# Re-timed software pipeline of the linear-attention output and routing phase: the split of the gated activations and all later stages run one trip later, on all five engines

A Trainium2 kernel in raw Bass, reviewed for correctness before it was run.

## The reference

~~~python
import numpy as np
import jax
import jax.numpy as jnp
def _softmax(x, axis=-1):
    return jax.nn.softmax(x, axis=axis)
def _gelu(x):
    return jax.nn.gelu(x, approximate=True)
def _silu(x):
    return jax.nn.silu(x)
def _sigmoid(x):
    return jax.nn.sigmoid(x)
def _layernorm(x, axis=-1, eps=1e-05):
    m = jnp.mean(x, axis=axis, keepdims=True)
    v = jnp.var(x, axis=axis, keepdims=True)
    return (x - m) / jnp.sqrt(v + eps)
def _scatter_add(tgt, idx, src, axis=0):
    return tgt.at[idx].add(src)
def _segment_sum(src, seg, n):
    return jax.ops.segment_sum(src, seg, n)
kernel_name = 'mk_seq_postln_d2_jaxref_r4_42e2cf'
def setup_inputs(seed: int=0):
    np.random.seed(seed)
    _w = jnp.asarray
    def _L0_attn_setup():
        import jax, jax.numpy as jnp
        import numpy as np
        DIM = 512
        N_HEADS = 32
        N_KV_HEADS = 8
        ROPE_THETA = 10000.0
        def _rope(x, theta):
            B, N, H, D = x.shape
            freq = theta ** (-(jnp.arange(D // 2, dtype=jnp.float32) * (2.0 / D)))
            phase = jnp.arange(N, dtype=jnp.float32)[:, None] * freq[None, :]
            c = jnp.cos(phase)[None, :, None, :]
            s = jnp.sin(phase)[None, :, None, :]
            x0, x1 = (x[..., 0::2], x[..., 1::2])
            return jnp.stack([x0 * c - x1 * s, x0 * s + x1 * c], axis=-1).reshape(B, N, H, D)
        key = jax.random.key(seed)
        k0, k1, k2, k3, k4 = jax.random.split(key, 5)
        B, N = (2, 256)
        kv_dim = DIM // (N_HEADS // N_KV_HEADS)
        return {'x': jax.random.normal(k0, (B, N, DIM), jnp.float32), 'wq': jax.random.normal(k1, (DIM, DIM), jnp.float32) * 0.02, 'wk': jax.random.normal(k2, (DIM, kv_dim), jnp.float32) * 0.02, 'wv': jax.random.normal(k3, (DIM, kv_dim), jnp.float32) * 0.02, 'wo': jax.random.normal(k4, (DIM, DIM), jnp.float32) * 0.02}
    _L0_attn_in = _L0_attn_setup()
    def _L0_ffn_setup():
        import jax, jax.numpy as jnp
        import numpy as np
        EPS = 1e-06
        Q_B = 128.0
        def layer_norm(x):
            mean = jnp.mean(x, axis=-1, keepdims=True)
            var = jnp.var(x, axis=-1, keepdims=True)
            return (x - mean) / jnp.sqrt(var + EPS)
        def absmax_quant(x):
            gamma = jnp.max(jnp.abs(x), axis=-1, keepdims=True)
            x_hat = jnp.clip(x * Q_B / gamma, -Q_B + EPS, Q_B - EPS)
            return x_hat * gamma / Q_B
        def ternarize_weights(w):
            gamma = jnp.mean(jnp.abs(w))
            return jnp.sign(jnp.round(w / (gamma + EPS))) * gamma
        def bitlinear(x, w):
            xn = layer_norm(x)
            x_hat = xn + jax.lax.stop_gradient(absmax_quant(xn) - xn)
            w_hat = w + jax.lax.stop_gradient(ternarize_weights(w) - w)
            return jnp.einsum('bsd,od->bso', x_hat, w_hat)
        key = jax.random.key(seed)
        k1, k2, k3 = jax.random.split(key, 3)
        B, S, D = (4, 512, 512)
        x = jax.random.normal(k1, (B, S, D), dtype=jnp.float32)
        w_fc = jax.random.normal(k2, (4 * D, D), dtype=jnp.float32) / np.sqrt(D)
        w_proj = jax.random.normal(k3, (D, 4 * D), dtype=jnp.float32) / np.sqrt(4 * D)
        return {'x': x, 'w_fc': w_fc, 'w_proj': w_proj}
    _L0_ffn_in = _L0_ffn_setup()
    def _L1_attn_setup():
        import jax, jax.numpy as jnp
        import numpy as np
        B, N, E = (4, 1024, 512)
        H_DIM = 512
        HEADS = 16
        DH = H_DIM // HEADS
        LN_EPS = 1e-05
        def _heads(t):
            b, n, _ = t.shape
            return t.reshape(b, n, HEADS, DH).transpose(0, 2, 1, 3)
        def _layernorm(x, g, b):
            mu = jnp.mean(x, axis=-1, keepdims=True)
            var = jnp.mean(jnp.square(x - mu), axis=-1, keepdims=True)
            return (x - mu) * jax.lax.rsqrt(var + LN_EPS) * g + b
        key = jax.random.key(seed)
        ks = jax.random.split(key, 10)
        s = 1.0 / np.sqrt(E)
        so = 1.0 / np.sqrt(H_DIM)
        return {'x': jax.random.normal(ks[0], (B, N, E), jnp.float32), 'Wqk': jax.random.normal(ks[1], (E, H_DIM), jnp.float32) * s, 'bqk': jnp.zeros((H_DIM,), jnp.float32), 'Wv': jax.random.normal(ks[2], (E, H_DIM), jnp.float32) * s, 'bv': jnp.zeros((H_DIM,), jnp.float32), 'Wu': jax.random.normal(ks[3], (E, H_DIM), jnp.float32) * s, 'bu': jnp.zeros((H_DIM,), jnp.float32), 'Wo': jax.random.normal(ks[4], (H_DIM, E), jnp.float32) * so, 'bo': jnp.zeros((E,), jnp.float32), 'ln_g': jnp.ones((H_DIM,), jnp.float32), 'ln_b': jnp.zeros((H_DIM,), jnp.float32)}
    _L1_attn_in = _L1_attn_setup()
    def _L1_ffn_setup():
        import jax, jax.numpy as jnp
        import numpy as np
        H = 512
        I = 352
        E = 16
        K = 2
        SI = I * 2
        def _swiglu(gu, inter):
            g, u = (gu[..., :inter], gu[..., inter:])
            return jax.nn.silu(g) * u
        key = jax.random.key(seed)
        ks = jax.random.split(key, 6)
        s = 0.02
        hidden_states = jax.random.normal(ks[0], (1, 256, H), dtype=jnp.float32)
        gate_w = jax.random.normal(ks[1], (E, H), dtype=jnp.float32) * s
        w_gate_up = jax.random.normal(ks[2], (E, H, 2 * I), dtype=jnp.float32) * s
        w_down = jax.random.normal(ks[3], (E, I, H), dtype=jnp.float32) * s
        shared_gate_up = jax.random.normal(ks[4], (H, 2 * SI), dtype=jnp.float32) * s
        shared_down = jax.random.normal(ks[5], (SI, H), dtype=jnp.float32) * s
        return {'hidden_states': hidden_states, 'gate_w': gate_w, 'w_gate_up': w_gate_up, 'w_down': w_down, 'shared_gate_up': shared_gate_up, 'shared_down': shared_down}
    _L1_ffn_in = _L1_ffn_setup()
    _d = {'L0_attn_x': _L0_attn_in['x'], 'L0_attn_wq': _L0_attn_in['wq'], 'L0_attn_wk': _L0_attn_in['wk'], 'L0_attn_wv': _L0_attn_in['wv'], 'L0_attn_wo': _L0_attn_in['wo'], 'L0_ffn_w_fc': _L0_ffn_in['w_fc'], 'L0_ffn_w_proj': _L0_ffn_in['w_proj'], 'L1_attn_Wqk': _L1_attn_in['Wqk'], 'L1_attn_bqk': _L1_attn_in['bqk'], 'L1_attn_Wv': _L1_attn_in['Wv'], 'L1_attn_bv': _L1_attn_in['bv'], 'L1_attn_Wu': _L1_attn_in['Wu'], 'L1_attn_bu': _L1_attn_in['bu'], 'L1_attn_Wo': _L1_attn_in['Wo'], 'L1_attn_bo': _L1_attn_in['bo'], 'L1_attn_ln_g': _L1_attn_in['ln_g'], 'L1_attn_ln_b': _L1_attn_in['ln_b'], 'L1_ffn_gate_w': _L1_ffn_in['gate_w'], 'L1_ffn_w_gate_up': _L1_ffn_in['w_gate_up'], 'L1_ffn_w_down': _L1_ffn_in['w_down'], 'L1_ffn_shared_gate_up': _L1_ffn_in['shared_gate_up'], 'L1_ffn_shared_down': _L1_ffn_in['shared_down']}
    _x0 = _d['L0_attn_x']
    _d['L0_attn_x'] = jax.random.normal(jax.random.fold_in(jax.random.key(seed), 1), (2, 1024, 512), dtype=_x0.dtype)
    del _x0
    return _d
def reference(L0_attn_x, L0_attn_wq, L0_attn_wk, L0_attn_wv, L0_attn_wo, L0_ffn_w_fc, L0_ffn_w_proj, L1_attn_Wqk, L1_attn_bqk, L1_attn_Wv, L1_attn_bv, L1_attn_Wu, L1_attn_bu, L1_attn_Wo, L1_attn_bo, L1_attn_ln_g, L1_attn_ln_b, L1_ffn_gate_w, L1_ffn_w_gate_up, L1_ffn_w_down, L1_ffn_shared_gate_up, L1_ffn_shared_down):
    def _L0_attn_ref(x, wq, wk, wv, wo):
        import jax, jax.numpy as jnp
        import numpy as np
        DIM = 512
        N_HEADS = 32
        N_KV_HEADS = 8
        ROPE_THETA = 10000.0
        def _rope(x, theta):
            B, N, H, D = x.shape
            freq = theta ** (-(jnp.arange(D // 2, dtype=jnp.float32) * (2.0 / D)))
            phase = jnp.arange(N, dtype=jnp.float32)[:, None] * freq[None, :]
            c = jnp.cos(phase)[None, :, None, :]
            s = jnp.sin(phase)[None, :, None, :]
            x0, x1 = (x[..., 0::2], x[..., 1::2])
            return jnp.stack([x0 * c - x1 * s, x0 * s + x1 * c], axis=-1).reshape(B, N, H, D)
        B, N, D = x.shape
        H, J = (N_HEADS, N_KV_HEADS)
        hd = D // H
        q = (x @ wq).reshape(B, N, H, hd)
        k = (x @ wk).reshape(B, N, J, hd)
        v = (x @ wv).reshape(B, N, J, hd)
        q = _rope(q, ROPE_THETA)
        k = _rope(k, ROPE_THETA)
        rep = H // J
        k = jnp.repeat(k, rep, axis=2)
        v = jnp.repeat(v, rep, axis=2)
        q = q.transpose(0, 2, 1, 3)
        k = k.transpose(0, 2, 1, 3)
        v = v.transpose(0, 2, 1, 3)
        scores = jnp.einsum('bhqd,bhkd->bhqk', q, k) / jnp.sqrt(jnp.float32(hd))
        causal = jnp.tril(jnp.ones((N, N), dtype=bool))
        scores = jnp.where(causal[None, None], scores, -jnp.inf)
        weight = jax.nn.softmax(scores, axis=-1)
        out = jnp.einsum('bhqk,bhkd->bhqd', weight, v)
        out = out.transpose(0, 2, 1, 3).reshape(B, N, D)
        return out @ wo
    def _L0_ffn_ref(x, w_fc, w_proj):
        import jax, jax.numpy as jnp
        import numpy as np
        EPS = 1e-06
        Q_B = 128.0
        def layer_norm(x):
            mean = jnp.mean(x, axis=-1, keepdims=True)
            var = jnp.var(x, axis=-1, keepdims=True)
            return (x - mean) / jnp.sqrt(var + EPS)
        def absmax_quant(x):
            gamma = jnp.max(jnp.abs(x), axis=-1, keepdims=True)
            x_hat = jnp.clip(x * Q_B / gamma, -Q_B + EPS, Q_B - EPS)
            return x_hat * gamma / Q_B
        def ternarize_weights(w):
            gamma = jnp.mean(jnp.abs(w))
            return jnp.sign(jnp.round(w / (gamma + EPS))) * gamma
        def bitlinear(x, w):
            xn = layer_norm(x)
            x_hat = xn + jax.lax.stop_gradient(absmax_quant(xn) - xn)
            w_hat = w + jax.lax.stop_gradient(ternarize_weights(w) - w)
            return jnp.einsum('bsd,od->bso', x_hat, w_hat)
        h = bitlinear(x, w_fc)
        h = jax.nn.gelu(h, approximate=False)
        return bitlinear(h, w_proj)
    def _L1_attn_ref(x, Wqk, bqk, Wv, bv, Wu, bu, Wo, bo, ln_g, ln_b):
        import jax, jax.numpy as jnp
        import numpy as np
        B, N, E = (4, 1024, 512)
        H_DIM = 512
        HEADS = 16
        DH = H_DIM // HEADS
        LN_EPS = 1e-05
        def _heads(t):
            b, n, _ = t.shape
            return t.reshape(b, n, HEADS, DH).transpose(0, 2, 1, 3)
        def _layernorm(x, g, b):
            mu = jnp.mean(x, axis=-1, keepdims=True)
            var = jnp.mean(jnp.square(x - mu), axis=-1, keepdims=True)
            return (x - mu) * jax.lax.rsqrt(var + LN_EPS) * g + b
        q = x @ Wqk + bqk
        k = x @ Wqk + bqk
        v = jax.nn.silu(x @ Wv + bv)
        u = jax.nn.silu(x @ Wu + bu)
        q = jax.nn.elu(_heads(q))
        kh = jax.nn.elu(_heads(k))
        vh = _heads(v)
        kv = jnp.einsum('bhnd,bhne->bhde', kh, vh)
        out = jnp.einsum('bhnd,bhde->bhne', q, kv)
        out = out.transpose(0, 2, 1, 3).reshape(x.shape[0], x.shape[1], H_DIM)
        out = _layernorm(out, ln_g, ln_b)
        out = u * out
        return out @ Wo + bo
    def _L1_ffn_ref(hidden_states, gate_w, w_gate_up, w_down, shared_gate_up, shared_down):
        import jax, jax.numpy as jnp
        import numpy as np
        H = 512
        I = 352
        E = 16
        K = 2
        SI = I * 2
        def _swiglu(gu, inter):
            g, u = (gu[..., :inter], gu[..., inter:])
            return jax.nn.silu(g) * u
        orig_shape = hidden_states.shape
        x = hidden_states.reshape(-1, H)
        logits = jnp.einsum('th,eh->te', x, gate_w)
        scores = jax.nn.softmax(logits, axis=-1)
        topk_w, topk_idx = jax.lax.top_k(scores, K)
        combine = jnp.sum(jax.nn.one_hot(topk_idx, E, dtype=x.dtype) * topk_w[..., None], axis=1)
        gu = jnp.einsum('th,ehj->etj', x, w_gate_up)
        h = _swiglu(gu, I)
        y = jnp.einsum('eti,eih,te->th', h, w_down, combine)
        gu_s = x @ shared_gate_up
        y = y + _swiglu(gu_s, SI) @ shared_down
        return y.reshape(orig_shape)
    x = L0_attn_x
    x = _layernorm(x + _L0_attn_ref(x, L0_attn_wq, L0_attn_wk, L0_attn_wv, L0_attn_wo), axis=-1)
    x = _layernorm(x + _L0_ffn_ref(x, L0_ffn_w_fc, L0_ffn_w_proj), axis=-1)
    x = _layernorm(x + _L1_attn_ref(x, L1_attn_Wqk, L1_attn_bqk, L1_attn_Wv, L1_attn_bv, L1_attn_Wu, L1_attn_bu, L1_attn_Wo, L1_attn_bo, L1_attn_ln_g, L1_attn_ln_b), axis=-1)
    x = _layernorm(x + _L1_ffn_ref(x, L1_ffn_gate_w, L1_ffn_w_gate_up, L1_ffn_w_down, L1_ffn_shared_gate_up, L1_ffn_shared_down), axis=-1)
    return x
_drawn_inputs = setup_inputs
def setup_inputs(seed=0):
    import zlib
    import numpy as np
    out = dict(_drawn_inputs(seed))
    spreads = {'L1_attn_bqk': (0.0, 0.1),
     'L1_attn_bv': (0.0, 0.1),
     'L1_attn_bu': (0.0, 0.1),
     'L1_attn_bo': (0.0, 0.1),
     'L1_attn_ln_g': (1.0, 0.2),
     'L1_attn_ln_b': (0.0, 0.1)}
    factors = {'L0_attn_wq': 8.0,
     'L0_attn_wk': 8.0,
     'L1_ffn_gate_w': 8.0,
     'L1_ffn_w_gate_up': 7.374,
     'L1_ffn_w_down': 7.325,
     'L1_ffn_shared_gate_up': 8.0,
     'L1_ffn_shared_down': 8.0}
    for name, (base, spread) in spreads.items():
        noise = np.random.default_rng([zlib.crc32(name.encode()), seed]).standard_normal(out[name].shape)
        drawn = base * np.exp(spread * noise) if base else spread * noise
        out[name] = jnp.asarray(drawn.astype(out[name].dtype))
    for name, factor in factors.items():
        out[name] = (out[name] * factor).astype(out[name].dtype)
    return out
~~~

## The kernel before

This version passed the check below.

Parts that the change does not touch are left out, as marked.

~~~python
from contextlib import ExitStack
import numpy as np
import concourse.bass as bass
from concourse import mybir
P = 128
D = 512
KC = D // P
B, N = 2, 1024
NT = B * N // P
TB = N // P
HQ, HKV, HD = 32, 8, 16
GQ = HQ // HKV
KV = HKV * HD
FF = 4 * D
HL = 16
DL = D // HL
NE, TOPK, FE = 16, 2, 352
LANES = 1
GS = P // LANES
STREAMS = 3
FETCHED = 1
STEPS = -(-(B * N * TOPK // GS + NE - 1) // LANES)
NG = LANES * STEPS
MOST = B * N // GS
SI = 2 * FE
WS = 64.0
LO_ROW = 32
KV_SCALE = 1.0 / 16
F32, F16, BF16 = mybir.dt.float32, mybir.dt.float16, mybir.dt.bfloat16
I32, U32 = mybir.dt.int32, mybir.dt.uint32
ALU = mybir.AluOpType
ACT = mybir.ActivationFunctionType
AX = mybir.AxisListType
# ... lines 34 to 61 left out
class Phase:
# ... lines 63 to 81 left out
    def sb(self, name, shape, dt):
        return self.ctx.enter_context(self.nc.sbuf_tensor(f"{self.name}_{name}", shape, dt))
    def ps(self, name, shape, dt):
        return self.ctx.enter_context(self.nc.psum_tensor(f"{self.name}_{name}", shape, dt))
    def sem(self, name):
        self.held.append(self.sem_ctx.enter_context(self.nc.semaphore(f"{self.name}_{name}")))
# ... lines 88 to 148 left out
class LayerNorm:
# ... lines 150 to 158 left out
    def statistics(self, dve, x, t, u):
# ... lines 160 to 163 left out
        dve.memset(self.pad[:, :], 0.0)
        dve.bn_aggr(self.mv[u][:, :], self.stats[u][:, :, :]).then_inc(self.s_mv, 1)
        dve.wait_ge(self.s_mv, t + 1)
        dve.tensor_scalar(self.var[u][:, :], self.mv[u][:, 1:2], self.eps, None, ALU.add).then_inc(self.s_var, 1)
    def root(self, pool, t, u):
        pool.wait_ge(self.s_var, t + 1)
        after(pool, self.s_used, t - 1)
# ... lines 171 to 175 left out
class AbsmaxQuantizer:
    LIMIT = (128.0 - 1e-6) / 128.0
# ... lines 178 to 190 left out
CHUNK = 2 * D
CHUNKS = D * FF // (P * CHUNK)
FIRST_UNIT = 3
EARLY = 2
# ... lines 195 to 202 left out
def project_qkv(nc, m, d, b, QT, KT, V):
    HB = HQ + 2 * HKV
    of = lambda fn: (lambda t: fn(t, t % 2))
    with Phase(nc, f"qkv{b}") as f:
# ... lines 207 to 235 left out
        with f.block() as block:
# ... lines 237 to 245 left out
            def _(pe):
                def xt(t, u):
                    pe.wait_ge(xl_done, t + 1)
                    after(pe, xt_evac, t - 1)
# ... lines 250 to 285 left out
            def _(act):
                def xhi(t, u):
                    after(act, xt_done, t - 1)
                    act.activation(x2[u][:, 0, :], m.X[:, t + b * TB, :], ACT.Copy).then_inc(xh_done, 1)
# ... lines 290 to 304 left out
                act.wait_ge(init_done, 3)
                def high(t, u):
                    if t in turn_at:
                        n = turn_at[t]
# ... lines 309 to 312 left out
            def _(dve):
# ... lines 314 to 319 left out
                dve.memset(V[:, :, :, HD:HD + 1], 1.0).then_inc(init_done, 1)
                def xevac(t, u):
                    dve.wait_ge(xt_done, t + 1)
                    after(dve, proj_done, t - 1)
                    dve.tensor_copy(xT[u][:, :, :, :], ps_xt[u][:, :, :, :]).then_inc(xt_evac, 1)
                def rope(t, u):
# ... lines 326 to 328 left out
                    H = HQ + HKV
# ... lines 330 to 375 left out
            def _(pool):
                pool.wait_ge(init_done, 3)
                def xlo(t, u):
                    pool.wait_ge(xh_done, t + 1)
                    after(pool, xt_done, t - 1)
# ... lines 381 to 411 left out
UNITS = [(qt, jg) for qt in range(TB) for jg in range(2)]
QUADS = [(x, kt) for x, (qt, _) in enumerate(UNITS) for kt in range(qt + 1)]
TWO_CHUNKS = [sum(1 for qt, _ in UNITS[:x + 1] if qt >= 4) for x in range(len(UNITS))]
def attention_order():
    PAIR, MASK, KEYS, VALUES, TURN, SWITCH, FILL = 0.22, 0.053, 0.24, 0.5, 0.45, 0.1, 0.17
    EXP, SUMS, ROWS, LANDING = 0.62, 0.9, 0.5, 3.2
    CAST, TURNS, COPY, PRODUCT, RESIDUAL, ROOT, NORM = 0.63, 0.45, 0.7, 2.6, 1.8, 0.7, 0.6
# ... lines 419 to 426 left out
    COMPARE, PIECE_IN, BESIDE = 7.9, 4.0, 4.4
# ... lines 428 to 518 left out
def attend(nc, m, d, b, QT, KT, V):
    ORDER = attention_order()
# ... lines 521 to 525 left out
    with Phase(nc, f"attn{b}") as f:
# ... lines 527 to 547 left out
        with f.block() as block:
            @block.tensor
            def _(pe):
                for kind, *a in ORDER:
# ... lines 552 to 620 left out
                    if kind == "w":
# ... lines 622 to 624 left out
                        products(pe, ps_y, lambda k: wT[t % 2][:, 0, k, :], lambda k: wT[t % 2][:, 1, k, :],
                                 lambda k: m.wo_h[:, k, :], lambda k: m.wo_l[:, k, :], KC).then_inc(y_done, 1)
            @block.scalar
            def _(act):
# ... lines 629 to 706 left out
            def _(pool):
                def chunk(c):
# ... lines 709 to 715 left out
                    pool.tensor_tensor(tern[u][:, :], raw[u][:, :], tern[u][:, :], ALU.subtract).then_inc(tern_done, 1)
                def load(c):
                    u = c % 2
                    pool.wait_ge(mt_done, c + FIRST_UNIT + 1)
# ... lines 720 to 734 left out
def ternary_ffn(nc, m, d):
    NB = FF // D
    NK = FF // P
    with Phase(nc, "ffn") as f:
# ... lines 739 to 765 left out
        X_TURN, H_TURN = 3, 5
# ... lines 767 to 773 left out
        with f.block() as block:
# ... lines 775 to 783 left out
            def _(pe):
                def fc(*banks):
# ... lines 786 to 796 left out
                    return fn
                def xt(t):
                    if t < EARLY:
                        return
# ... lines 801 to 829 left out
            def _(act):
# ... lines 831 to 837 left out
                def square(t):
# ... lines 839 to 842 left out
                    act.activation(hn[u][:, :], h[u][:, :, :].rearrange("p n k -> p (n k)"), ACT.Square,
                                   bias=back[u][:, :], accum_out=spread[u][:, :]).then_inc(square_done, 1)
                def xhi(t):
                    if t < EARLY:
                        return
# ... lines 848 to 871 left out
            def _(dve):
# ... lines 873 to 875 left out
                def x_norm(t):
# ... lines 877 to 883 left out
                    q_x.apply(dve, xn[u][:, :], t - EARLY, u)
                def xlo(t):
                    if t < EARLY:
                        return
# ... lines 888 to 898 left out
                def h_var(t):
                    u = t % 2
                    dve.wait_ge(square_done, t + 1)
                    dve.tensor_scalar(var[u][:, :], spread[u][:, :], 1.0 / FF, 1e-6, ALU.mult, ALU.add).then_inc(var_done, 1)
                def h_clip(t):
                    dve.wait_ge(hn_done, t + 1)
                    q_h.apply(dve, hn[t % 2][:, :], t, t % 2)
                def hlo(*chunks):
# ... lines 907 to 913 left out
                    return fn
                def residual(t):
                    u = t % 2
                    dve.wait_ge(y_done, t + 1)
# ... lines 918 to 921 left out
                    ln_r.statistics(dve, r[u][:, None, :], t, u)
                def norm(t):
                    ln_r.normalize(dve, m.X[:, t, :], r[t % 2][:, :], t, t % 2)
                def next_low(t):
                    i, k = divmod(t, KC)
                    dve.wait_ge(w1h_done, t + 1)
                    dve.scalar_tensor_tensor(m.w1[:, i, 1, k, :], raw[t % 4][:, :], WS, m.w1[:, i, 0, k, :],
                                             ALU.mult, ALU.subtract).then_inc(w1l_done, 1)
                unrolled(NT, [(H_TURN, h_clip), (6, residual), (0, x_stats), (H_TURN, hlo(0)), (6, norm), (H_TURN, hlo(1)), (4, h_mean),
                              (H_TURN, hlo(2)), (1, next_low), (4, h_var), (H_TURN, hlo(3)), (1, x_norm), (X_TURN, xlo)])
            @block.gpsimd
            def _(pool):
# ... lines 934 to 941 left out
                def x_root(t):
                    if t >= EARLY:
                        ln_x.root(pool, t - EARLY, t % 2)
                unrolled(NT, [(0, x_root), (6, lambda t: ln_r.root(pool, t, t % 2)), (4, h_root)])
FCH = [(0, P), (P, P), (2 * P, FE - 2 * P)]
LAST = slice(0, FCH[2][1])
PIECES = KC + len(FCH)
LIN_EXPERTS = 14
class ExpertSplit:
# ... lines 951 to 963 left out
    def part(self, i, c):
# ... lines 965 to 969 left out
        return self.m.ws_d[0:rows, c, kd, :]
    def load(self, sp, i):
        e, k, kd, rows, width = self.piece(i)
        after(sp, self.lo_done, i - self.ring + 1)
# ... lines 974 to 982 left out
        else:
            sp.dma_start(raw, self.d["L1_ffn_shared_down"][kd * P:kd * P + rows, :]).then_inc(sem, 16)
    def store(self, sp, i):
        if i >= self.kept:
            return
# ... lines 988 to 992 left out
    def transfers(self, sp):
        lag = self.ring - 2
        for i in range(self.count + lag):
            if i < self.count:
                self.load(sp, i)
            if i >= lag:
                self.store(sp, i - lag)
    def wait_stored(self, sp):
        for u in range(self.ring):
            after(sp, self.stored[u], 16 * len(range(u, self.kept, self.ring)))
    def high(self, act, i):
        u, turn = i % self.ring, i // self.ring
        _, _, _, rows, width = self.piece(i)
# ... lines 1006 to 1009 left out
    def low(self, dve, i):
        _, _, _, rows, width = self.piece(i)
        dve.wait_ge(self.hi_done, i + 1)
        dve.scalar_tensor_tensor(self.part(i, 1), self.raw[i % self.ring][0:rows, 0:width], WS, self.part(i, 0),
                                 ALU.mult, ALU.subtract).then_inc(self.lo_done, 1)
    def spread(self, fn, eng, tiles):
        def at(t):
            for i in range(t * self.count // tiles, (t + 1) * self.count // tiles):
# ... lines 1018 to 1026 left out
def linear_features(nc, m, d):
    with Phase(nc, "lin") as f:
# ... lines 1029 to 1041 left out
        k_done, v_done, u_done, kv_done, kt_done, kth_done, ktl_done, kvh_done, kvl_done = f.sems(
            "k_done v_done u_done kv_done kt_done kth_done ktl_done kvh_done kvl_done")
        split = ExpertSplit(f, m, d, 6, 0, LIN_EXPERTS, 0)
        with f.block() as block:
            @block.sync
            def _(sp):
                sp.wait_ge(b_zero, 1)
                for i, n in enumerate(("bqk", "bv", "bu", "bo")):
                    for row in (0, LO_ROW):
                        sp.dma_start(brow[row:row + 1, i, :], d[f"L1_attn_{n}"][None, :]).then_inc(b_in, 16)
                split.transfers(sp)
                for i, n in enumerate(("ln_g", "ln_b")):
                    sp.dma_start(m.ln_gb[:, i, :], d[f"L1_attn_{n}"][None, :].to_broadcast([P, D])).then_inc(m.gb_in, 16)
                split.wait_stored(sp)
            @block.tensor
            def _(pe):
                def xt(t):
                    u = t % 2
                    after(pe, xl_done, t - 1)
# ... lines 1061 to 1076 left out
                def kv(t):
# ... lines 1078 to 1089 left out
                    last.then_inc(kt_done, 1)
                unrolled(NT, [(1, xt), (2, z), (3, kv)])
            @block.scalar
            def _(act):
                def xhi(t):
                    act.wait_ge(xt_done, t + 1)
                    after(act, z_done, t * 3 - 3)
# ... lines 1097 to 1119 left out
                def biases(t):
                    if t == 0:
                        act.wait_ge(b_in, 16 * 8)
                        act.activation(m.bias[:, :, :], brow, ACT.Copy, scale=WS).then_inc(bh_done, 1)
                unrolled(NT, [(1, xhi), (1, biases), (2, nonlinear), (3, kt_hi), (3, kv_hi),
                              (1, split.spread(split.high, act, NT))])
            @block.vector
            def _(dve):
                dve.memset(m.kv[:, :, :, :, :], 0.0).then_inc(zero_done, 1)
                def biases(t):
                    if t == 0:
                        dve.wait_ge(bh_done, 1)
                        dve.scalar_tensor_tensor(m.bias[low_row, :, :], m.U[low_row, NT - 4:NT, :], WS, m.bias[low_row, :, :],
                                                 ALU.mult, ALU.subtract).then_inc(bl_done, 1)
                def xlo(t):
                    u = t % 2
                    dve.wait_ge(xh_done, t + 1)
# ... lines 1137 to 1153 left out
                def kv_lo(t):
# ... lines 1155 to 1158 left out
                    for a in range(4):
                        s = slice(a * DL, (a + 1) * DL)
                        dve.wait_ge(kvh_done, 4 * b + a + 1)
                        dve.scalar_tensor_tensor(m.kv[s, b, 1, :, s], ps_kv[b][s, :, s], KV_SCALE / (2 * WS), m.kv[s, b, 0, :, s],
                                                 ALU.mult, ALU.subtract).then_inc(kvl_done, 1)
                unrolled(NT, [(1, xlo), (1, biases), (2, features), (3, kt_lo), (3, kv_lo),
                              (1, split.spread(split.low, dve, NT))])
            @block.gpsimd
            def _(pool):
# ... lines 1168 to 1177 left out
def linear_output_and_route(nc, m, d):
    with Phase(nc, "out") as f:
# ... lines 1180 to 1183 left out
        x2 = [f.sb(f"x2{u}", [P, 2, D], F16) for u in range(2)]
        gate = f.sb("gate", [NE, D], F32)
        gT = f.sb("gT", [P, 2, KC, NE], F16)
        ps_q = [f.ps(f"ps_q{u}", [P, KC, P], F32) for u in range(2)]
        ps_w = [f.ps(f"ps_w{u}", [P, 2, KC, P], F16) for u in range(2)]
        ps_y = [f.ps(f"ps_y{u}", [P, D], F32) for u in range(2)]
        ps_x = f.ps("ps_x", [P, 2, KC, P], F16)
        ps_l = f.ps("ps_l", [P, KC + 1, NE], F32)
        ln_q = LayerNorm(f, m, "lnq", 1e-5 * KV_SCALE ** 2)
        ln_r = LayerNorm(f, m, "lnr", 1e-5)
        q_done, n1_done, n2_done, w_done, wh_done, wl_done, wt_done, wt_evac, y_done, r_done = f.sems(
            "q_done n1_done n2_done w_done wh_done wl_done wt_done wt_evac y_done r_done")
        gate_in, g_done, gh_done, gl_done, xh_done, xl_done, xt_done, xt_evac, l_done, l_evac = f.sems(
            "gate_in g_done gh_done gl_done xh_done xl_done xt_done xt_evac l_done l_evac")
        tables_in = f.sem("tables_in")
        back = [f.sb(f"back{u}", [P, 1], F32) for u in range(2)]
        shift = [f.sb(f"shift{u}", [P, 1], F32) for u in range(2)]
        back_done, shift_done, gb_done = f.sems("back_done shift_done gb_done")
        stored = [f.sem(f"stored{u}") for u in range(2)]
        split = ExpertSplit(f, m, d, 4, LIN_EXPERTS, NE - LIN_EXPERTS, 1)
        x2_rows = m.x2_d.rearrange("(t p) n -> t p n", p=P)
        with f.block() as block:
            @block.sync
            def _(sp):
                sp.dma_start(gate[:, :], d["L1_ffn_gate_w"]).then_inc(gate_in, 16)
                sp.dma_start(m.tables[:, :], d["consts"][:, TABLES + 32:CONST_COLS]).then_inc(tables_in, 16)
                def rows(t):
                    sp.wait_ge(xl_done, t + 1)
                    sp.dma_start(x2_rows[t], x2[t % 2][:, :, :].rearrange("p a n -> p (a n)")).then_inc(stored[t % 2], 16)
                unrolled(NT, [(0, split.spread(split.load, sp, NT)), (3, split.spread(split.store, sp, NT)), (5, rows)])
                split.wait_stored(sp)
                sp.wait_ge(tables_in, 16)
                for u in range(2):
                    sp.wait_ge(stored[u], 16 * NT // 2)
            @block.tensor
            def _(pe):
                def router(t):
                    if t == 0:
                        pe.wait_ge(gate_in, 16)
                        for k in range(KC):
                            last = pe.transpose(ps_l[:, k, :], gate[:, k * P:(k + 1) * P], m.ident[0:NE, 0:NE])
                        last.then_inc(g_done, 1)
                def q(t):
                    u = t % 2
                    after(pe, n1_done, t - 1)
                    s = slice(t * P, (t + 1) * P)
                    for g in range(KC):
                        for n, (a, c) in enumerate(((0, 0), (0, 1), (1, 0))):
                            last = pe.matmul(ps_q[u][:, g, :], m.kT[:, a, g, s], m.kv[:, t // TB, c, g, :], start=(n == 0), stop=(n == 2))
                    last.then_inc(q_done, 1)
                def wt(t):
                    u = t % 2
                    pe.wait_ge(wl_done, t + 1)
                    after(pe, wt_evac, t - 1)
                    transpose_parts(pe, ps_w[u], w2[u], m).then_inc(wt_done, 1)
                def wo(t):
                    u = t % 2
                    pe.wait_ge(wt_evac, t + 1)
                    after(pe, r_done, t - 1)
                    weighed(pe, m, ps_y[u][:, :], 3, wT[u])
                    biased(pe, m, ps_y[u][:, :], 3).then_inc(y_done, 1)
                def xt(t):
                    pe.wait_ge(xl_done, t + 1)
                    after(pe, xt_evac, t)
                    transpose_parts(pe, ps_x, x2[t % 2], m).then_inc(xt_done, 1)
                def logit(t):
                    if t == 0:
                        pe.wait_ge(gl_done, 1)
                    pe.wait_ge(xt_evac, t + 1)
                    after(pe, l_evac, t)
                    s = slice(t * P, (t + 1) * P)
                    for k in range(KC):
                        for n, (a, c) in enumerate(((0, 0), (0, 1), (1, 0), (1, 1))):
                            last = pe.matmul(ps_l[:, KC, :], m.xT3[:, a, k, s], gT[:, c, k, :],
                                             start=(k == 0 and n == 0), stop=(k == KC - 1 and n == 3))
                    last.then_inc(l_done, 1)
                unrolled(NT, [(3, wo), (2, wt), (0, q), (7, logit), (6, xt), (2, router)])
            @block.scalar
            def _(act):
                def router(t):
                    if t == 0:
                        act.wait_ge(g_done, 1)
                        act.activation(gT[:, 0, :, :], ps_l[:, 0:KC, :], ACT.Copy, scale=WS).then_inc(gh_done, 1)
                def whi(t):
                    u = t % 2
                    act.wait_ge(w_done, t + 1)
                    after(act, wt_done, t - 1)
                    act.activation(w2[u][:, 0, :], w[u][:, :], ACT.Copy).then_inc(wh_done, 1)
                def wevac(t):
                    u = t % 2
                    act.wait_ge(wt_done, t + 1)
                    after(act, y_done, t - 1)
                    act.activation(wT[u][:, :, :, :], ps_w[u][:, :, :, :], ACT.Copy).then_inc(wt_evac, 1)
                def xhi(t):
                    u = t % 2
                    act.wait_ge(ln_r.s_used, t + 1)
                    after(act, xt_done, t - 1)
                    after(act, stored[u], 16 * (t // 2))
                    act.activation(x2[u][:, 0, :], m.X[:, t, :], ACT.Copy).then_inc(xh_done, 1)
                def xevac(t):
                    act.wait_ge(xt_done, t + 1)
                    act.activation(m.xT3[:, :, :, t * P:(t + 1) * P], ps_x[:, :, :, :], ACT.Copy).then_inc(xt_evac, 1)
                def norm(t):
                    u = t % 2
                    act.wait_ge(shift_done, t + 1)
                    act.activation(m.X[:, t, :], r[u][:, :], ACT.Identity, scale=ln_r.rstd[u][:, :],
                                   bias=shift[u][:, :]).then_inc(ln_r.s_used, 1)
                unrolled(NT, [(2, wevac), (1, whi), (4, norm), (5, xhi), (6, xevac), (2, split.spread(split.high, act, NT)), (3, router)])
            @block.vector
            def _(dve):
                def router(t):
                    if t == 0:
                        dve.wait_ge(gh_done, 1)
                        dve.scalar_tensor_tensor(gT[:, 1, :, :], ps_l[:, 0:KC, :], WS, gT[:, 0, :, :], ALU.mult,
                                                 ALU.subtract).then_inc(gl_done, 1)
                def stats(t):
                    dve.wait_ge(q_done, t + 1)
                    ln_q.statistics(dve, ps_q[t % 2][:, :, :].rearrange("p g n -> p (g n)")[:, None, :], t, t % 2)
                def gating(t):
                    u = t % 2
                    after(dve, wl_done, t - 1)
                    dve.scalar_tensor_tensor(w[u][:, :], ps_q[u][:, :, :].rearrange("p g n -> p (g n)"),
                                             ln_q.mv[u][:, 0:1], m.ln_gb[:, 0, :], ALU.subtract, ALU.mult).then_inc(n1_done, 1)
                    dve.wait_ge(n1_done, t + 1)
                    dve.wait_ge(ln_q.s_rstd, t + 1)
                    dve.scalar_tensor_tensor(w[u][:, :], w[u][:, :], ln_q.rstd[u][:, :], m.ln_gb[:, 1, :],
                                             ALU.mult, ALU.add).then_inc(ln_q.s_used, 1)
                def residual(t):
                    u = t % 2
                    dve.wait_ge(y_done, t + 1)
                    dve.scalar_tensor_tensor(r[u][:, :], ps_y[u][:, :], 1.0 / WS, m.X[:, t, :],
                                             ALU.mult, ALU.add).then_inc(r_done, 1)
                    dve.wait_ge(r_done, t + 1)
                    ln_r.statistics(dve, r[u][:, None, :], t, u)
                    after(dve, shift_done, t - 1)
                    dve.tensor_scalar(back[u][:, :], ln_r.mv[u][:, 0:1], -1.0, None, ALU.mult).then_inc(back_done, 1)
                def levac(t):
                    dve.wait_ge(l_done, t + 1)
                    dve.tensor_copy(m.logits[:, t, :], ps_l[:, KC, :]).then_inc(l_evac, 1)
                dve.wait_ge(m.gb_in, 32)
                dve.tensor_scalar(m.ln_gb[:, :, :], m.ln_gb[:, :, :], 0.5 / WS, None, ALU.mult).then_inc(gb_done, 1)
                dve.wait_ge(gb_done, 1)
                unrolled(NT, [(1, gating), (0, stats), (3, residual), (7, levac),
                              (2, split.spread(split.low, dve, NT)), (4, router)])
            @block.gpsimd
            def _(pool):
                def wlo(t):
                    u = t % 2
                    pool.wait_ge(wh_done, t + 1)
                    after(pool, wt_done, t - 1)
                    pool.tensor_tensor(w2[u][:, 1, :], w[u][:, :], w2[u][:, 0, :], ALU.subtract).then_inc(wl_done, 1)
                def xlo(t):
                    u = t % 2
                    pool.wait_ge(xh_done, t + 1)
                    after(pool, xt_done, t - 1)
                    after(pool, stored[u], 16 * (t // 2))
                    pool.tensor_tensor(x2[u][:, 1, :], m.X[:, t, :], x2[u][:, 0, :], ALU.subtract).then_inc(xl_done, 1)
                def gate(t):
                    u = t % 2
                    pool.wait_ge(ln_q.s_used, t + 1)
                    pool.tensor_tensor(w[u][:, :], m.U[:, t, :], w[u][:, :], ALU.mult).then_inc(w_done, 1)
                def turn_back(t):
                    u = t % 2
                    ln_r.root(pool, t, u)
                    pool.wait_ge(ln_r.s_rstd, t + 1)
                    pool.wait_ge(back_done, t + 1)
                    pool.tensor_tensor(shift[u][:, :], back[u][:, :], ln_r.rstd[u][:, :], ALU.mult).then_inc(shift_done, 1)
                unrolled(NT, [(1, gate), (0, lambda t: ln_q.root(pool, t, t % 2)), (1, wlo), (3, turn_back), (5, xlo)])
class SharedHalf:
    def __init__(self, f, m, banks, gate_up, down):
        self.m, self.banks, self.gate_up_part, self.down_part = m, banks, gate_up, down
        self.th = [f.sb(f"th{u}", [P, FE], F32) for u in range(2)]
        self.a_ = [f.sb(f"a{u}", [P, FE], F32) for u in range(2)]
        self.h = [f.sb(f"h{u}", [P, FE], F32) for u in range(2)]
        self.h2 = [f.sb(f"h2{u}", [P, 2, FE], F16) for u in range(2)]
        self.hT = [f.sb(f"hT{u}", [P, 2, 3, P], F16) for u in range(2)]
        self.ps_g = [[f.ps(f"ps_g{u}{n}", [P, FE], F32) for n in range(2)] for u in range(2)]
        self.ps_h = f.ps("ps_h", [P, 2, 3, P], F16)
        self.ps_y = [f.ps(f"ps_y{u}", [P, D], F32) for u in range(banks)]
        self.g_done, self.th_done, self.a_done, self.h_done, self.hh_done, self.hl_done = f.sems(
            "g_done th_done a_done h_done hh_done hl_done")
        self.ht_done, self.ht_evac, self.y_done, self.acc_done = f.sems("ht_done ht_evac y_done acc_done")
    def gate_up(self, pe, t):
        m, u = self.m, t % 2
        after(pe, self.h_done, t - 1)
        s = slice(t * P, (t + 1) * P)
        for n in range(2):
            products(pe, self.ps_g[u][n][:, :], lambda k: m.xT3[:, 0, k, s], lambda k: m.xT3[:, 1, k, s],
                     lambda k: self.gate_up_part(0, k, n), lambda k: self.gate_up_part(1, k, n), KC).then_inc(self.g_done, 1)
    def turn(self, pe, t):
        pe.wait_ge(self.hl_done, t + 1)
        after(pe, self.ht_evac, t)
# ... lines 1376 to 1388 left out
    def tanh(self, act, t):
        act.wait_ge(self.g_done, 2 * t + 1)
        after(act, self.a_done, t - 1)
        act.activation(self.th[t % 2][:, :], self.ps_g[t % 2][0][:, :], ACT.Tanh, scale=0.5 / WS).then_inc(self.th_done, 1)
    def high(self, act, t):
        act.wait_ge(self.h_done, t + 1)
        after(act, self.ht_done, t - 1)
# ... lines 1396 to 1423 left out
def load_shared(sp, d, s, raw_g, raw_d, w_in):
    gate, up, down = shared_weights(d, s)
    for n, w in enumerate((gate, up)):
        sp.dma_start(raw_g[:, :, n, :], w.rearrange("(k p) n -> p k n", p=P)).then_inc(w_in, 16)
    sp.dma_start(raw_d[:, 0:2, :], down[0:2 * P, :].rearrange("(k p) n -> p k n", p=P)).then_inc(w_in, 16)
# ... lines 1429 to 1440 left out
def shared_and_combine(nc, m, out):
    with Phase(nc, "moe") as f:
        half = SharedHalf(f, m, 2, lambda c, k, n: m.ws_g[:, c, k, n, :], lambda c, k, size: m.ws_d[0:size, c, k, :])
        yg = [f.sb(f"yg{u}", [P, 2, D], F32) for u in range(2)]
        yg_in = m.yg_in
# ... lines 1446 to 1448 left out
        with f.block() as block:
# ... lines 1450 to 1456 left out
            def _(pe):
                unrolled(NT, [(3, lambda t: half.down(pe, t)), (2, lambda t: half.turn(pe, t)),
                              (0, lambda t: half.gate_up(pe, t))])
            @block.scalar
            def _(act):
                unrolled(NT, [(1, lambda t: half.high(act, t)), (2, lambda t: half.evacuate(act, t)),
                              (0, lambda t: half.tanh(act, t))])
            @block.vector
            def _(dve):
                def combine(t):
# ... lines 1467 to 1475 left out
                    ln.statistics(dve, m.X[:, t, :][:, None, :], t, u)
                def norm(t):
                    ln.normalize(dve, m.X[:, t, :], m.X[:, t, :], t, t % 2)
                unrolled(NT, [(1, lambda t: half.swiglu(dve, t)), (5, norm), (3, combine)])
            @block.gpsimd
            def _(pool):
                def fetch(t):
# ... lines 1483 to 1485 left out
                    for c in range(2):
                        after(pool, yg_used, 2 * t - 2)
                        pool.indirect_dma_start(yg[t % 2][:, c, :], None, m.y_d, bass.IndirectOffsetOnAxis(
                            ap=m.slot[:, c * NT + t:c * NT + t + 1], axis=0)).then_inc(yg_in[t % 2][c], 16)
                unrolled(NT, [(4, lambda t: ln.root(pool, t, t % 2)), (1, lambda t: half.low(pool, t)), (2, fetch)])
def dispatch(nc, m):
    NB = 2 * NT
    with Phase(nc, "disp") as f:
        half = SharedHalf(f, m, 1, lambda c, k, n: m.ws_g[:, c, k, n, :], lambda c, k, size: m.ws_d[0:size, c, k, :])
        hot16 = f.sb("hot16", [P, NB, NE], F16)
        earlier = f.sb("earlier", [P, P], F16)
# ... lines 1497 to 1530 left out
        with f.block() as block:
            @block.vector
            def _(dve):
# ... lines 1534 to 1617 left out
                done(dve.tensor_scalar(earlier[:, :], m.masks[:, 0, :], -1.0, None, ALU.is_lt))
                unrolled(NT, [(1, lambda t: half.swiglu(dve, t)), (3, lambda t: half.accumulate(dve, t)),
                              (1, lambda t: table_part(t) if t < 8 else None),
                              (2, lambda t: table_part(t) if t == NT - 1 else None)])
            @block.tensor
            def _(pe):
# ... lines 1624 to 1630 left out
                def tokens(t):
                    if t == NT - 1:
                        pe.wait_ge(rows_in, 16)
                        pe.transpose(ps_pre[:, 0:STEPS], rows[:, :], m.ident[0:STEPS, 0:STEPS]).then_inc(tok_done, 1)
                unrolled(NT, [(3, lambda t: half.down(pe, t)), (2, lambda t: half.turn(pe, t)),
                              (0, lambda t: half.gate_up(pe, t)), (1, counts), (2, tokens)])
            @block.scalar
            def _(act):
                def exps(t):
                    if t == 0:
                        act.wait_ge(shifted_done, 1)
                        act.activation(e[:, :, :], shifted[:, :, :], ACT.Exp, scale=1.0 / WS).then_inc(exp_done, 1)
                unrolled(NT, [(1, lambda t: half.high(act, t)), (2, lambda t: half.evacuate(act, t)),
                              (0, lambda t: half.tanh(act, t)), (1, exps)])
            @block.sync
            def _(sp):
# ... lines 1647 to 1657 left out
            def _(pool):
                def scatter(t):
# ... lines 1660 to 1662 left out
                    for b in range(4 * t, min(4 * t + 4, NB)):
                        pool.indirect_dma_start(m.token_d, bass.IndirectOffsetOnAxis(ap=m.slot[:, b:b + 1], axis=0),
                                                m.token_ids[:, b % NT:b % NT + 1], None).then_inc(scattered, 16)
                unrolled(NT, [(1, lambda t: half.low(pool, t)), (8, scatter)])
                pool.wait_ge(token_done, 1)
                for t in range(2):
# ... lines 1669 to 1671 left out
def sparse_experts(nc, m, d):
    with Phase(nc, "sparse") as f:
# ... lines 1674 to 1693 left out
        with f.block() as block:
# ... lines 1695 to 1724 left out
            def _(pe):
                def xt(t):
                    u = t % 2
                    pe.wait_ge(x_in[u], 16 * (t // 2 + 1))
# ... lines 1729 to 1734 left out
                def half(n, t):
# ... lines 1736 to 1743 left out
                    last.then_inc(gu_done, 1)
                def gate(t):
                    pe.wait_ge(xt_evac, t + 1)
                    pe.wait_ge(g_in[t % STREAMS], 16 * LANES * (t // STREAMS + 1))
# ... lines 1748 to 1792 left out
            def _(dve):
                def xevac(t):
                    u = t % 2
                    dve.wait_ge(xt_done, t + 1)
# ... lines 1797 to 1828 left out
def linear_attention_and_route(nc, m, d):
    with ExitStack() as ctx:
        def sb(name, shape, dt):
            return ctx.enter_context(nc.sbuf_tensor(name, shape, dt))
# ... lines 1833 to 1836 left out
        m.gb_in = ctx.enter_context(nc.semaphore("gb_in"))
# ... lines 1838 to 1841 left out
def experts(nc, m, d, out):
    with ExitStack() as ctx:
        def sb(name, shape, dt):
            return ctx.enter_context(nc.sbuf_tensor(name, shape, dt))
        m.x2_d = nc.dram_tensor("x2_d", (B * N, 2 * D), F16, kind="Internal").ap()
        m.token_d = nc.dram_tensor("token_d", (NG * GS, 1), F32, kind="Internal").ap()
        m.y_d = nc.dram_tensor("y_d", (NG * GS, D), F32, kind="Internal").ap()
# ... lines 1849 to 1856 left out
        m.scattered = ctx.enter_context(nc.semaphore("scattered"))
        m.x_in = [ctx.enter_context(nc.semaphore(f"x_in{u}")) for u in range(2)]
        m.yg_in = [[ctx.enter_context(nc.semaphore(f"yg_in{u}{c}")) for c in range(2)] for u in range(2)]
# ... lines 1860 to 1865 left out
        m.g_in = [ctx.enter_context(nc.semaphore(f"g_in{r}")) for r in range(STREAMS)]
        m.d_in = [ctx.enter_context(nc.semaphore(f"d_in{r}")) for r in range(STREAMS)]
        m.y_out = [ctx.enter_context(nc.semaphore(f"y_out{u}")) for u in range(2)]
# ... lines 1869 to 1880 left out
TABLES = 4 * P + 2 * TB * HD
CONST_COLS = TABLES + 32 + NE + 8 + NE * NE + 2 * NT + NT
def build(nc, d, out):
    m = Memory()
    with ExitStack() as ctx:
        def sb(name, shape, dt):
            return ctx.enter_context(nc.sbuf_tensor(name, shape, dt))
# ... lines 1888 to 1900 left out
        m.later_in = ctx.enter_context(nc.semaphore("later_in"))
        m.piece_in = [ctx.enter_context(nc.semaphore(f"piece_in{u}")) for u in range(2)]
# ... lines 1903 to 1907 left out
        with ExitStack() as layer0:
            def l0(name, shape, dt):
                return layer0.enter_context(nc.sbuf_tensor(name, shape, dt))
# ... lines 1911 to 1913 left out
            with ExitStack() as attn:
                def la(name, shape, dt):
                    return attn.enter_context(nc.sbuf_tensor(name, shape, dt))
# ... lines 1917 to 1921 left out
                with nc.sbuf_tensor("O", [P, TB, D], F32) as m.O:
                    QT = m.arena[:, :].rearrange("p (h n) -> p h n", n=N)
                    with nc.sbuf_tensor("KT", [P, HKV, N], F16) as KT, \
                            nc.sbuf_tensor("V", [P, TB, HKV, 32], F32) as V:
# ... lines 1926 to 1929 left out
        m.gate_d = nc.dram_tensor("gate_d", (NE * P, 2 * KC * 2 * FE), F16, kind="Internal").ap()
        m.down_d = nc.dram_tensor("down_d", (NE * P, 2 * 3 * D), F16, kind="Internal").ap()
        experts(nc, m, d, out)
_INS = ['L0_attn_x', 'L0_attn_wq', 'L0_attn_wk', 'L0_attn_wv', 'L0_attn_wo', 'L0_ffn_w_fc', 'L0_ffn_w_proj',
# ... lines 1934 to 1939 left out
def _constants():
# ... lines 1941 to 1952 left out
    small = (np.tile(np.eye(32), (4, 1)),
# ... lines 1954 to 1961 left out
def kernel(**inputs):
# ... lines 1963 to 1968 left out
    for name in _INS:
        a = _np.ascontiguousarray(inputs[name])
        arrays[f"in_{name}_dram"] = a
        d[name] = nc.dram_tensor(f"in_{name}_dram", a.shape, _mybir.dt.from_np(a.dtype), kind="ExternalInput").ap()
    a = _constants()
    arrays["in_consts_dram"] = a
    d["consts"] = nc.dram_tensor("in_consts_dram", a.shape, _mybir.dt.float32, kind="ExternalInput").ap()
    out = nc.dram_tensor("out_0_dram", (B, N, D), _mybir.dt.float32, kind="ExternalOutput").ap()
# ... lines 1977 to 1980 left out
~~~

## The change

The change gives the output phase a deeper software pipeline. The high/low split of the gated activations (`whi`, `wlo`) moves to the trip after `gate`, so the scalar and pool engines no longer wait on each other inside one trip. Every later stage follows one trip later: transposes, output projection, residual, norm, row stores, router logits. The scalar and pool lists are also reordered so that the split comes early in a trip.

~~~diff
--- before.py
+++ after.py
@@ -1209,9 +1209,9 @@
                 sp.dma_start(m.tables[:, :], d["consts"][:, TABLES + 32:CONST_COLS]).then_inc(tables_in, 16)
                 def rows(t):
                     sp.wait_ge(xl_done, t + 1)
                     sp.dma_start(x2_rows[t], x2[t % 2][:, :, :].rearrange("p a n -> p (a n)")).then_inc(stored[t % 2], 16)
-                unrolled(NT, [(0, split.spread(split.load, sp, NT)), (3, split.spread(split.store, sp, NT)), (5, rows)])
+                unrolled(NT, [(0, split.spread(split.load, sp, NT)), (3, split.spread(split.store, sp, NT)), (6, rows)])
                 split.wait_stored(sp)
                 sp.wait_ge(tables_in, 16)
                 for u in range(2):
                     sp.wait_ge(stored[u], 16 * NT // 2)
@@ -1256,9 +1256,9 @@
                         for n, (a, c) in enumerate(((0, 0), (0, 1), (1, 0), (1, 1))):
                             last = pe.matmul(ps_l[:, KC, :], m.xT3[:, a, k, s], gT[:, c, k, :],
                                              start=(k == 0 and n == 0), stop=(k == KC - 1 and n == 3))
                     last.then_inc(l_done, 1)
-                unrolled(NT, [(3, wo), (2, wt), (0, q), (7, logit), (6, xt), (2, router)])
+                unrolled(NT, [(4, wo), (3, wt), (0, q), (8, logit), (7, xt), (2, router)])
             @block.scalar
             def _(act):
                 def router(t):
                     if t == 0:
@@ -1287,9 +1287,9 @@
                     u = t % 2
                     act.wait_ge(shift_done, t + 1)
                     act.activation(m.X[:, t, :], r[u][:, :], ACT.Identity, scale=ln_r.rstd[u][:, :],
                                    bias=shift[u][:, :]).then_inc(ln_r.s_used, 1)
-                unrolled(NT, [(2, wevac), (1, whi), (4, norm), (5, xhi), (6, xevac), (2, split.spread(split.high, act, NT)), (3, router)])
+                unrolled(NT, [(2, whi), (3, wevac), (5, norm), (6, xhi), (7, xevac), (2, split.spread(split.high, act, NT)), (3, router)])
             @block.vector
             def _(dve):
                 def router(t):
                     if t == 0:
@@ -1322,9 +1322,9 @@
                     dve.tensor_copy(m.logits[:, t, :], ps_l[:, KC, :]).then_inc(l_evac, 1)
                 dve.wait_ge(m.gb_in, 32)
                 dve.tensor_scalar(m.ln_gb[:, :, :], m.ln_gb[:, :, :], 0.5 / WS, None, ALU.mult).then_inc(gb_done, 1)
                 dve.wait_ge(gb_done, 1)
-                unrolled(NT, [(1, gating), (0, stats), (3, residual), (7, levac),
+                unrolled(NT, [(1, gating), (0, stats), (4, residual), (8, levac),
                               (2, split.spread(split.low, dve, NT)), (4, router)])
             @block.gpsimd
             def _(pool):
                 def wlo(t):
@@ -1347,9 +1347,9 @@
                     ln_r.root(pool, t, u)
                     pool.wait_ge(ln_r.s_rstd, t + 1)
                     pool.wait_ge(back_done, t + 1)
                     pool.tensor_tensor(shift[u][:, :], back[u][:, :], ln_r.rstd[u][:, :], ALU.mult).then_inc(shift_done, 1)
-                unrolled(NT, [(1, gate), (0, lambda t: ln_q.root(pool, t, t % 2)), (1, wlo), (3, turn_back), (5, xlo)])
+                unrolled(NT, [(1, gate), (2, wlo), (0, lambda t: ln_q.root(pool, t, t % 2)), (4, turn_back), (6, xlo)])
 class SharedHalf:
     def __init__(self, f, m, banks, gate_up, down):
         self.m, self.banks, self.gate_up_part, self.down_part = m, banks, gate_up, down
         self.th = [f.sb(f"th{u}", [P, FE], F32) for u in range(2)]
~~~

## The check

The check is the build for the chip, then a run in the instruction-level simulator with its race detector on. The run must end, and the outputs must be finite and agree with the reference within bounds. The ways it can end:

A. it passes
B. a data race: two accesses to the same memory (SBUF, PSUM or DRAM) that nothing orders, a PSUM bank conflict among them
C. a semaphore race: a wait that different increments can meet, or an increment or clear that is not ordered with a wait and can change what the wait sees
D. deadlock or hang: instructions wait on each other for ever, whether the build finds the cycle, the simulator stops, or the run times out
E. NaN or inf turns up in an output or on the way
F. wrong values: finite, but they differ from the reference by more than the check allows
G. a read of memory that was never written or still holds another tile's data, or an access out of bounds
H. the build refuses the kernel: no space, an operand or instruction that the hardware rules do not allow, or a check of the builder such as low-precision accumulation
I. the chip stops the program with an error

## The review, before the run

`unrolled` is taken to run its list in order, once per trip `s`, with `t = s - lag`. The interleaved lists elsewhere in the kernel only make sense that way.

**Deadlock.** In trip s, PE needs only results from trip s-1 or earlier:
- `wo(s-4)` needs `wevac` of ACT trip s-1.
- `wt(s-3)` needs `wlo` of pool trip s-1.
- `xt(s-7)` needs `xlo` of pool trip s-1.

ACT needs PE of the same trip (`wevac`, `xevac`). DVE needs PE and ACT. Pool needs DVE and ACT, and SP `rows(s-6)` needs pool. The order PE, ACT, DVE, pool, SP has no cycle. The expert loads still lead `split.high` by two trips.

**Buffers closed by an explicit wait.**
- `w[u]`: `gating` has `after(dve, wl_done, t - 1)`, and `wlo` itself waits for `whi`.
- `w2[u]`: both writers wait for `wt_done` t-1.
- `wT[u]` waits for `y_done`; `ps_w[u]` needs `wt_evac`, and `ps_y[u]` needs `r_done`.
- `ps_q[u]`: `n1_done`, with `stats` earlier on the same engine.
- `ps_x`: `xt_evac` t. `ps_l`: `l_evac` t, and `gl_done` for the router's use of the bank.
- `x2[u]`: `xt_done` plus `stored[u]` at `16 * (t // 2)`, which counts exactly the earlier stores of that slot.
- `ln_r.rstd` and `shift[u]`: `root` waits for `s_used` t-1, so `norm(t-2)` is done. `back[u]`: `shift_done` t-1.

Increment counts, shapes, dtypes, PSUM use (8 banks) and arithmetic are unchanged.

**Buffer without an explicit wait: `r[u]`.** It has two slots. `residual(t)` on DVE writes it after only `dve.wait_ge(y_done, t + 1)`. `norm(t-2)` on ACT reads the same slot in `act.activation(m.X[:, t, :], r[u][:, :], ACT.Identity, ...)` and signals `ln_r.s_used`. `residual` does not wait on `s_used` before its write. The `shift_done` wait comes after the write and proves only that `turn_back` ran.

The `y_done` chain does not help. `wo(t)` needs `wevac(t)`, which is in the same ACT trip as `norm(t-2)` and comes before it, in both the old and the new list.

In the old version the order came from the expert weight split. DVE's `split.low` in trip s waits for `hi_done` from ACT's `split.high` in trip s, which is listed after `norm(s-4)`. `residual(s-2)` runs on DVE in trip s+1. The split has lag 2 and 16 tiles, so it covers trips 2 to 17. By its arguments it holds (2+1)*7 = 21 pieces, so every tile has at least one. Trip 17 covers `norm(13)` before `residual(15)`, which is the last pair needed.

Now `norm` has lag 5 and `residual` lag 4, while the split still has lag 2. Trip s covers `norm(s-5)` before `residual(s-3)`. The last split trip, 17, covers `norm(12)` before `residual(14)`. The pair `norm(13)` (ACT trip 18) and `residual(15)` (DVE trip 19) on `r[1]` is left out.

Other paths for that pair:
- `wo(15)` on PE trip 19 needs `wevac(15)`, which directly precedes `norm(13)` in ACT trip 18.
- PE trip 18 ends with `xt(11)`, which needs `xhi(11)` and `xevac(10)`, both ACT trip 17.
- DVE trip 18 has `residual(14)` and `levac(10)`. `logit(10)` again reaches only ACT trip 17.
- `xhi(12)` and `xevac(11)` follow `norm(13)`, but on PE only `logit(11)` and `xt(12)` consume them, after `wo(15)`.
- `ln_r.root(15)` waits for `s_used` 14, but only after `residual(15)`.

No chain orders the read before the write. In time, `norm(13)` would probably finish during the matmuls of `wo(15)`, so values would likely be right. A detector that follows semaphores should still report the write. The Trainium skill's architecture overview says that engines run in parallel and synchronize only through semaphores.

The least trusted place is the write of `r[u]` in `residual` for the last tile. The missing line is `after(dve, ln_r.s_used, t - 1)` before it.

Chances: A 11%, B 82%, C 2%, D 2%, E 0.5%, F 1%, G 0.5%, H 0.5%, I 0.5%.

Forecast: B

## The result

The version failed with a data race.

~~~text
RaceCondition: Single-core race (core 0)
WRITE(out_r1) without proper synchronization with prior op READ(out_r1) which is Activation instruction #1199, but this WRITE is only synchronized with Activation instructions through #1198.
Prior Instruction I-17772 : ACT Activation wait:S[out_shift_done]>=14 out=[dt.float32@X_set+6656:[[8192, 128], [1, 512]]] in=[dt.float32@out_r1_set:[[512, 128], [1, 512]], dt.float32@out_shift1_set:[[1, 128], [1, 1]], dt.float32@out_lnr_rstd1_set:[[1, 128], [1, 1]], 0] func=ActivationFunctionType.Identity  update:S[out_lnr_used]++1
Current Instruction I-18228 : DVE TensorScalarPtr wait:S[out_y_done]>=16 out=[dt.float32@out_r1_set:[[512, 128], [1, 512]]] in=[dt.float32@out_ps_y1_set:[[512, 128], [1, 512]], 0.015625, dt.float32@X_set+7680:[[8192, 128], [1, 512]]] op0=AluOpType.mult reverse0=False op1=AluOpType.add reverse1=False apply_transpose=False is_tensor_scalar_addr=False is_scalar_tensor_tensor=True is_tensor_tensor_scan=False negate_second_output=False  update:S[out_r_done]++1
~~~

## The repair

A later version passed the same check. Against the failing version:

~~~diff
--- before.py
+++ after.py
@@ -1305,18 +1305,19 @@
                     dve.scalar_tensor_tensor(w[u][:, :], ps_q[u][:, :, :].rearrange("p g n -> p (g n)"),
                                              ln_q.mv[u][:, 0:1], m.ln_gb[:, 0, :], ALU.subtract, ALU.mult).then_inc(n1_done, 1)
                     dve.wait_ge(n1_done, t + 1)
                     dve.wait_ge(ln_q.s_rstd, t + 1)
                     dve.scalar_tensor_tensor(w[u][:, :], w[u][:, :], ln_q.rstd[u][:, :], m.ln_gb[:, 1, :],
                                              ALU.mult, ALU.add).then_inc(ln_q.s_used, 1)
                 def residual(t):
                     u = t % 2
                     dve.wait_ge(y_done, t + 1)
+                    after(dve, ln_r.s_used, t - 1)
                     dve.scalar_tensor_tensor(r[u][:, :], ps_y[u][:, :], 1.0 / WS, m.X[:, t, :],
                                              ALU.mult, ALU.add).then_inc(r_done, 1)
                     dve.wait_ge(r_done, t + 1)
                     ln_r.statistics(dve, r[u][:, None, :], t, u)
                     after(dve, shift_done, t - 1)
                     dve.tensor_scalar(back[u][:, :], ln_r.mv[u][:, 0:1], -1.0, None, ALU.mult).then_inc(back_done, 1)
                 def levac(t):
                     dve.wait_ge(l_done, t + 1)
                     dve.tensor_copy(m.logits[:, t, :], ps_l[:, KC, :]).then_inc(l_evac, 1)
~~~

## Why

`r` has two slots. `residual(t)` on DVE writes `r[u]`, and `norm(t-2)` on ACT reads the same slot. Before the write, `residual` waits only in `dve.wait_ge(y_done, t + 1)`. No line there waits for `ln_r.s_used`, which `norm` raises when it has read the slot.

**The message.** The write waits for `out_y_done>=16`, so t + 1 = 16 and it is `residual(15)`; its operand `X_set+7680` is 15 × 512. The read waits for `out_shift_done>=14`, so it is `norm(13)`; its output `X_set+6656` is 13 × 512. Both tiles are odd, hence `out_r1`.

**Why the direct chain stops one instruction short.** `residual(15)` needs `wo(15)`, which waits for `wt_evac` 16, raised by `wevac(15)`. Taking trip = tile + lag, `wevac` has lag 3 and `norm` lag 5, so both `wevac(15)` and `norm(13)` run in ACT trip 18. No listed stage comes between them: `(3, wevac), (5, norm)`. That fits a write ordered only through #1198 when the read is #1199.

**Why the old version passed.** There too `wevac(t)` came before `norm(t-2)` within one ACT trip, so `y_done` did not order the pair. An unrelated path did. `split.low` on DVE waits for `hi_done`, which `split.high` on ACT evidently raises (its lines are partly left out), and `split.high` comes after `norm` in the ACT list. `split.low` and `split.high` both have lag 2.

- Before: `norm(t-2)` ran in ACT trip t+2, and `residual(t)` in DVE trip t+3. The DVE `split.low` of trip t+2 lay between them. For t = 15 that is trip 17, the last split trip (2 to 17).
- After: `norm(t-2)` runs in trip t+3 and `residual(t)` in trip t+4. The split of trip t+3 is needed. For t = 14 that is trip 17, which exists. For t = 15 it is trip 18, when the split has run out.

So exactly one pair loses its cover, the pair the message names. This assumes every tile has a piece. By the constructor's arguments, three groups of `PIECES` = 7 would give 21 pieces over 16 tiles, so each tile would get one or two; the line that sets the count is left out.

The `shift_done` waits do not help. `after(dve, shift_done, t - 1)` stands after the write of `r[u]`, and `shift_done` for a tile shows that `turn_back` ran for it, not that `norm` has read that tile's slot.

**The repair.** It has one added line, `after(dve, ln_r.s_used, t - 1)`, ahead of the write. For t = 15 it requires 14 increments, so `norm(0)` to `norm(13)` are complete. In this phase `norm` is the only printed place that raises `ln_r.s_used`. The line cures the fault: it waits for the reader itself, for every tile that reuses a slot, instead of leaning on the weight split. It adds no cycle that the printed code shows, since `norm(13)` is in ACT trip 18 and `residual(15)` in DVE trip 19. No other line changed, so the re-timing itself is kept.

**Not settled.** The message holds one report. Which wait ordered the pair in the old version is read from the code and from counting, since no run printed it. Whether any value was actually wrong in the failing run is not shown.

## On a chip

It could do harm: the skill's overview page says that engines run in parallel and synchronize only through semaphores, so a late `norm(13)` could read rows already overwritten by `residual(15)` and put wrong values into `m.X`, with no error to be expected. The code puts the matmuls of `wo(15)` between the last ordered ACT instruction and the write, which makes the overlap less likely but does not exclude it. No chip run is shown.

## The review in hindsight

The review chose the right letter and named the exact pair, slot and missing line. The deciding step was to ask what had ordered `r[u]` in the old version, once `dve.wait_ge(y_done, t + 1)` proved insufficient. It found the order in the weight split, whose lag did not move, and then counted to the end: "The last split trip, 17, covers `norm(12)` before `residual(14)`."

The message agrees closely. The review said that `wevac(15)` "directly precedes `norm(13)` in ACT trip 18", and the tool reported order through #1198 with the read at #1199. The repair is the line the review proposed, `after(dve, ln_r.s_used, t - 1)`.

Its remark that `norm(13)` would probably finish during the matmuls of `wo(15)` is an estimate that no run tests. It was rightly kept apart from the forecast.

## What to carry to other kernels

When pipeline lags are moved, list for each reused slot the wait that orders the new write after the last read. If that order comes only from an unrelated stage that happens to sit between the two, check whether that stage moved as well. Count the last trips, because a stage that keeps its old lag can end before the stages that were moved later, and the cover can vanish for the final tile alone. A wait on the reader's own completion semaphore, placed before the write and counted to the slot's last reader, does not take its order from the lags; check the count, and check that the wait closes no cycle with the new lags.
